# A change to a kernel

A Trainium2 kernel in Tile. Each change is traced through the code before it is run; then its result is given, and at the end why.

## The kernel

This version passes the check below. Parts that the changes do not touch are left out, as marked.

~~~python
import itertools
from contextlib import ExitStack
import concourse.bass as bass
import concourse.tile as tile
from concourse import mybir
from concourse.masks import make_identity
from concourse._compat import with_exitstack
F32 = mybir.dt.float32
BF16 = mybir.dt.bfloat16
FP8 = mybir.dt.float8e4
I32 = mybir.dt.int32
U8 = mybir.dt.uint8
# ... lines 13 to 15 left out
PSUM = bass.MemoryType.PSUM
P = 128
# ... lines 18 to 22 left out
def kernel_body(
# ... lines 24 to 38 left out
    e_bhh: bass.AP,
    n_wih: bass.AP,
    n_whh: bass.AP,
    n_bih: bass.AP,
    n_bhh: bass.AP,
    neigh_w: bass.AP,
    lin_w: bass.AP,
    out: bass.AP,
):
    nc = tc.nc
    N, F = x.shape
    NT = -(-N // P)
    FC = F // P
    HD = a1.shape[0] // 2
    H = F // HD
    K = gat_w.shape[0]
    GT = 4
    CB = 4
    W = GT * P
    CT = 32
# ... lines 59 to 70 stand in the diff
        return tc.tile_pool(name=name, bufs=bufs, reuse_waits="tile", **kw)
    const = ctx.enter_context(tc.tile_pool(name="const", bufs=1))
    xpool = ctx.enter_context(tc.tile_pool(name="xpool", bufs=1))
    small = ctx.enter_context(tc.tile_pool(name="small", bufs=4))
    dram = ctx.enter_context(tc.tile_pool(name="dram", bufs=1, space=bass.MemoryType.DRAM))
    ident = const.tile([P, P], F32, name="ident")
    make_identity(nc, ident)
    offdiag = const.tile([P, P], F32, name="offdiag")
    nc.vector.tensor_scalar(offdiag, ident, -1.0, 1.0, ALU.mult, ALU.add)
    offdiag_h = const.tile([P, P], BF16, name="offdiag_h")
    nc.vector.tensor_copy(offdiag_h, offdiag)
    neg_half = const.tile([P, 1], F32, name="neg_half")
    nc.gpsimd.memset(neg_half, -0.5)
# ... lines 84 to 103 stand in the diff
        mv = small.tile([P, 2], F32, tag="bn_mv", name="bn_mv", bufs=12)
        nc.vector.bn_aggr(mv[:n], bst[:n])
        rstd = small.tile([P, 1], F32, tag="bn_rs", name="bn_rs", bufs=12)
        nc.vector.tensor_scalar(rstd[:n], mv[:n, 1:2], EPS, None, ALU.add)
        nc.gpsimd.tensor_tensor(rstd[:n], rstd[:n], neg_half[:n], ALU.pow)
        return mv[:n, 0:1], rstd[:n]
    def layernorm(dst, src, n):
        mean, rs = moments(src, n)
        nc.vector.tensor_scalar(dst[:n], src[:n], mean, rs, ALU.subtract, ALU.mult)
    def transposed(ps, pool, src, n, tag):
        pt = ps.tile([P, 4, P], F32, tag="tr", name="tr")
        for f in range(FC):
            nc.tensor.transpose(pt[:, f, :n], src[:n, f * P : (f + 1) * P], ident[:n, :n])
        dst = pool.tile([P, FC, P], F32, tag=tag, name=tag)
        nc.scalar.copy(dst[:, :, :n], pt[:, :FC, :n])
        return dst
    def rows_of_columns(ps, dst, col, n):
        m = dst.shape[1]
        pt = ps.tile([P, 4, P], F32, tag="tr", name="tr")
# ... lines 123 to 132 left out
    def load_block(pool, lo, hi, b, bufs):
        c0, c1 = blocks[b]
        s = pool if bufs is None else pool.tile([P, CB, W], F32, tag="blk", name="blk", bufs=bufs)
        for t in range(lo, hi):
            n, at = sz(t), (t - lo) * P
            nc.sync.dma_start(s[:, : c1 - c0, at : at + n], adj_t[t, :, c0:c1, :n])
            if c0 <= t < c1:
                d = s[:, t - c0, at : at + n]
                nc.gpsimd.tensor_tensor(d, d, offdiag[:, :n], ALU.mult)
        return s
# ... lines 143 to 145 left out
    def weights(pool, name, w, queue=nc.sync):
        wt = pool.tile([P, w.shape[0] // P, w.shape[1]], F32, name=name)
        queue.dma_start(wt, w.rearrange("(c p) j -> p c j", p=P))
        return wt
    def layer2_end(ps, pool, lwn, t, y):
        n = sz(t)
        xt = transposed(ps, pool, y, n, "xt")
        pz = ps.tile([P, 2 * F], F32, tag="pz", name="pz")
        for f in range(FC):
            nc.tensor.matmul(pz[:n], xt[:, f, :n], lwn[:, f, :], start=(f == 0), stop=(f == FC - 1))
        nc.scalar.copy(h3[t][:n], pz[:n, F:])
        nc.vector.tensor_tensor(y[:n], y[:n], pz[:n, :F], ALU.add)
        nc.gpsimd.dma_start(y3_d[t], y[:n])
    def gru_columns(pool, b, bih, bhh):
        raw = pool.tile([P, 2, 3 * FC], F32, tag="braw", name="braw", bufs=2)
        for i, src in enumerate((bih, bhh)):
            nc.scalar.dma_start(raw[:, i], src.rearrange("(c p) -> p c", p=P))
        nc.vector.tensor_tensor(raw[:, 0, : 2 * FC], raw[:, 0, : 2 * FC], raw[:, 1, : 2 * FC], ALU.add)
        nc.vector.tensor_scalar(
            b[:, 0:2].rearrange("p a c -> p (a c)"), raw[:, 0, : 2 * FC], 0.5, None, ALU.mult
# ... lines 166 to 180 stand in the diff
        w = width(lo, hi)
        acc = [ps_s.tile([P, W], F32, tag="s", name="s") for f in range(FC)]
        for bi, (c0, c1) in enumerate(blocks):
            s = load_block(*((eblk, lo, hi, bi, 4) if loads % 5 else (early, lo, hi, bi, None)))
            loads += 1
            for c2 in range(c0, c1, 2):
                for f in range(FC):
                    for c in range(c2, min(c2 + 2, c1)):
                        nc.tensor.matmul(
                            acc[f][:, :w], xs[c][:, f * P : (f + 1) * P], s[:, c - c0, :w],
                            start=(c == 0), stop=(c == NT - 1),
                        )
                yield c2
        supt = eblk.tile([P, FC, W], F32, tag="supt", name="supt", bufs=2)
        for f in range(FC):
            nc.scalar.copy(supt[:, f, :w], acc[f][:, :w])
        edges.append((g, supt))
    uw = const.tile([P, FC, K], F32, name="uw")
    lwn_d = dram.tile([P, FC, 2 * F], F32, name="lwn_d")
    def load_lwn(pool):
        lwn = pool.tile([P, FC, 2 * F], F32, name="lwn", bufs=1)
        nc.sync.dma_start(lwn, lwn_d)
        return lwn
    b_edge, b_node = (const.tile([P, 4, FC], F32, name=f"bcol{i}") for i in range(2))
    negative = const.tile([P, NT], F32, name="negative")
    nc.gpsimd.memset(negative, 0.0)
    TILES = P // CT
# ... lines 208 to 220 left out
    if True:
# ... lines 222 to 230 left out
        if True:
            def load_fall(dst, g, queue):
                at, w = spans[g][0] * P, width(*spans[g])
                off = at - spans[g - g % 2][0] * P
                queue.dma_start(dst[:, :, off : off + w], bcast_rows(fall_d, at, w))
            def layer1_projection(pool, t):
                n = sz(t)
                xt = transposed(ps_t, pool, xs[t], n, "xt")
# ... lines 239 to 251 left out
                pf = ps_t.tile([P, 4, P], F32, tag="tr", name="pf")
# ... lines 253 to 261 left out
            with pool("l0", 2) as l0:
# ... lines 263 to 280 left out
                with pool("prep", side="right") as prep:
                    a1_b = prep.tile([P, 2 * HD], F32, name="a1_b")
                    nc.scalar.dma_start(a1_b, bcast(a1, 2 * HD))
                    for f in range(FC):
                        for s in range(2):
                            tmp = prep.tile([P, H, HD], F32, tag="t1", name="t1")
# ... lines 287 to 292 left out
                            at = s * (H + F)
                            nc.vector.tensor_reduce(w1_a[:, f, at : at + H], tmp, AX.X, ALU.add)
                    for k in range(K):
                        wk = weights(prep, f"wk{k}", gat_w[k], nc.scalar)
# ... lines 297 to 305 left out
                    accs = [ps_acc.tile([P, 512], F32, tag="acc", name="acc") for _ in range(ahead)]
# ... lines 307 to 324 left out
                    acc = ps_acc.tile([P, 512], F32, tag="acc", name="acc")
# ... lines 326 to 333 left out
                    for o in range(FC):
                        pt = ps_t.tile([P, 4, P], F32, tag="tr", name="pt")
# ... lines 336 to 338 left out
                    for i in range(FC):
                        pt = ps_m.tile([P, 2 * F], F32, tag="pm", name="pt")
# ... lines 341 to 354 left out
                for t in range(ahead + 1, NT):
                    s = load_strip(l0, t)
                    last, acc = acc, ps_acc.tile([P, 512], F32, tag="acc", name="acc")
# ... lines 358 to 364 left out
            if True:
                banks = [range(g, min(g + TILES, len(spans))) for g in range(0, len(spans), TILES)]
# ... lines 367 to 373 left out
                def edge_part(t, m):
                    for b, w, acc in zip(banks, bw, pu):
                        for j, g in enumerate(b):
                            at = spans[g][0] * P
# ... lines 378 to 381 left out
                def edge_logits(pool, rows):
                    evs = rows.tile([P, len(banks), W], F32, tag="supt", name="evs", bufs=2)
                    for b, w, acc in zip(banks, bw, pu):
                        full = len(b) * CT
                        parts = pool.tile([P, W], F32, tag="parts", name="parts")
                        nc.scalar.copy(parts[:full, :w], acc[:full, :w])
                        pe = ps_t.tile([P, 4, P], F32, tag="tr", name="pe").rearrange("p i q -> p (i q)")
                        nc.tensor.matmul(
                            pe[: K * TILES, :w], add_parts[:full].rearrange("p k j -> p (k j)"), parts[:full, :w],
                            start=True, stop=True,
                        )
                        ev = evs[: K * TILES, b.start // TILES]
                        nc.scalar.copy(ev[:, :w], pe[: K * TILES, :w])
                        nc.vector.scalar_tensor_tensor(ev[:, :w], ev[:, :w], ALPHA, ev[:, :w], ALU.mult, ALU.max)
                        pc = ps_t.tile([P, 4, P], F32, tag="tr", name="pc")
                        for i in range(w // P):
                            nc.tensor.transpose(
                                pc[:, i, : K * TILES], ev[:, i * P : (i + 1) * P], ident[: K * TILES, : K * TILES]
# ... lines 400 to 409 stand in the diff
                    at = (t - [lo for lo, hi in spans if hi > t][0]) * P
                    pt = ps_t.tile([P, 4, P], F32, tag="tr", name="tr")
                    for q in range(H // 2):
                        nc.tensor.transpose(pt[:n, q, :], sums[q][s][:, at : at + n], ident)
                    nc.tensor.transpose(pt[:n, H // 2, :], dens[s][:, at : at + n], ident)
                    nc.gpsimd.tensor_tensor(xs[t][:n], xs[t][:n], beta_b[:n], ALU.add)
                    yield
                    rden = small.tile([P, H // 2, 2], F32, tag="rdenh", name="rdenh")
                    totals = pt[:n, H // 2, :].rearrange("p (q i c) -> p q i c", i=2, c=CT)[:, :, :, CT - 1]
                    if s == 0:
                        nc.vector.reciprocal(rden[:n], totals)
                    else:
                        for q in range(H // 2):
                            nc.vector.reciprocal(rden[:n, q], totals[:, q ^ s])
                    o = pool.tile([P, F], F32, tag="o", name="o", bufs=len(ended))
                    nc.vector.tensor_tensor(
                        o[:n].rearrange("p (h d) -> p h d", d=HD),
                        pt[:n, : H // 2, :].rearrange("p q (i d) -> p (q i) d", d=HD),
                        rden[:n].rearrange("p q i -> p (q i)")[:, :, None].to_broadcast([n, H, HD]),
                        ALU.mult,
                    )
                    mean, rs = moments(o, n)
                    nc.vector.scalar_tensor_tensor(o[:n], o[:n], mean, gamma_b[:n], ALU.subtract, ALU.mult)
                    yield
                    nc.vector.scalar_tensor_tensor(o[:n], o[:n], rs, xs[t][:n], ALU.mult, ALU.add)
                    mean, rs = moments(o, n)
                    yield
                    nc.vector.tensor_scalar(xs[t][:n], o[:n], mean, rs, ALU.subtract, ALU.mult)
                def mask_row(m, t):
                    nc.scalar.copy(m[:, :N], mask[:, t, :])
# ... lines 440 to 448 stand in the diff
                    nc.vector.tensor_tensor(own, own, offdiag_h[:n, :n], ALU.mult)
                    pm = ps_t.tile([P, 4, P], F32, tag="tr", name="pm")
                    for f in range(FC):
                        nc.tensor.matmul(
                            pm[:n, 0, :K], xt[:, f, :n], uw[:, f, :], start=(f == 0), stop=(f == FC - 1)
                        )
                    u = small.tile([P, K], F32, tag="u", name="u")
                    nc.scalar.copy(u[:n], pm[:n, 0, :K])
                    left = u[:n]
                    for i in range(3):
                        part = u_parts[:n, t, i * K : (i + 1) * K]
                        split.tensor_copy(part, left)
                        if i < 2:
                            r = small.tile([P, K], F32, tag="u_left", name="u_left")
                            split.tensor_tensor(r[:n], left, part, ALU.subtract)
                            left = r[:n]
                    for _ in range(gap):
                        yield
# ... lines 467 to 480 left out
                for g in range(0, len(spans), 2):
                    segs = spans[g : g + 2]
                    at, w = segs[0][0] * P, width(segs[0][0], segs[-1][1])
                    if g >= 4:
                        falls.append(fallp.tile([P, H, 2 * W], F32, tag="fall_b", name="fall_b"))
# ... lines 486 to 490 left out
                    def step(c):
# ... lines 492 to 498 left out
                        if q == 1 and c % 2 == 0 and c // 2 < len(halves):
                            t = ended[c // 2][0]
                            rows = two_rows[t % 2]
# ... lines 502 to 507 left out
                    for q in range(H // 2):
                        acc = [ps_acc.tile([P, W], F32, tag="acc", name="acc") for _ in segs]
                        den = ps_acc.tile([P, W], F32, tag="acc", name="den")
# ... lines 511 to 539 left out
                        got = []
# ... lines 541 to 549 left out
                def more(n):
# ... lines 551 to 568 left out
                ends = [layer1_end(tail, *a) for a in ended]
# ... lines 570 to 581 left out
            pt = ps_t.tile([P, 4, P], F32, tag="tr", name="pl")
# ... lines 583 to 587 left out
    def gru_t(ps, pool, dst, xt_in, ht, w, wih, whh, b):
        for j in range(FC):
            got = {}
            for i, nm in enumerate(("r", "z", "h", "n")):
                lo = min(i, 2) * F + j * P
                terms = []
                if nm != "n":
                    terms += [(whh[:, f, lo : lo + P], ht[:, f, :w]) for f in range(FC)]
                if nm != "h":
                    terms += [(wih[:, f, lo : lo + P], xt_in[:, f, :w]) for f in range(FC)]
                g = ps.tile([P, W], F32, tag="gate", name="gate")
                for q, (lt, rt) in enumerate(terms):
                    nc.tensor.matmul(g[:, :w], lt, rt, start=(q == 0), stop=(q == len(terms) - 1))
                if nm == "n":
                    got[nm] = g
                else:
                    s = pool.tile([P, W], F32, tag=f"g_{nm}", name=f"g_{nm}")
                    nc.scalar.activation(
                        s[:, :w], g[:, :w], AF.Identity if nm == "h" else AF.Tanh,
                        scale=0.5, bias=b[:, i, j : j + 1],
                    )
                    got[nm] = s
            r, z, h, n = got["r"][:, :w], got["z"][:, :w], got["h"][:, :w], got["n"][:, :w]
            nc.vector.scalar_tensor_tensor(r, r, 1.0, h, ALU.add, ALU.mult)
            nc.vector.tensor_tensor(r, r, n, ALU.add)
            nc.scalar.activation(r, r, AF.Tanh, bias=b[:, 3, j : j + 1])
            nc.vector.tensor_tensor(h, ht[:, j, :w], r, ALU.subtract)
            nc.vector.scalar_tensor_tensor(z, z, 1.0, h, ALU.add, ALU.mult)
            nc.vector.scalar_tensor_tensor(dst[:, j, :w], z, 0.5, r, ALU.mult, ALU.add)
    def store_stats(ps, pool, lo, hi):
        at, w = lo * P, width(lo, hi)
        pt = ps.tile([P, 4, P], F32, tag="tr", name="pst")
        for t in range(lo, hi):
            n = sz(t)
            nc.tensor.transpose(
                pt[: 2 * K, t - lo, :n], st[:n, t].rearrange("p i k -> p (i k)"), ident[:n, :n]
# ... lines 624 to 630 stand in the diff
        with (
            pool("e_rows", side="right") as rows,
            pool("ps_e", 1, space=PSUM) as ps_e,
            pool("ps_g", 4, space=PSUM) as ps_g,
        ):
            nc.vector.reciprocal(rdeg, rdeg)
# ... lines 637 to 663 stand in the diff
                nc.vector.scalar_tensor_tensor(
                    dtmp[:n, :n], blk, 1.0, ident[:n, :n], ALU.mult, ALU.mult, accum_out=diag[:n, t : t + 1]
                )
                nc.vector.tensor_tensor(blk, blk, offdiag[:n, :n], ALU.mult)
                none = rows.tile([P, N], BF16, tag="none", name="none", bufs=2)
                nc.vector.tensor_scalar(none[:n], a[:n], 0.0, NEG_INF, ALU.is_equal, ALU.mult)
                for k in range(K):
                    z = rows.tile([P, N], F32, tag="z", name="z", bufs=3)
                    nc.vector.tensor_tensor_reduce(
                        out=z[:n], in0=e_b[:n, k, :], in1=none[:n], scale=-1.0, scalar=HIGHEST,
                        op0=ALU.add, op1=ALU.min, accum_out=st[:n, t, 0, k : k + 1],
                    )
                    den = small.tile([P, 1], F32, tag="den", name="den")
                    nc.scalar.activation(
                        z[:n], z[:n], AF.Exp, scale=-1.0, bias=st[:n, t, 0, k : k + 1], accum_out=den[:n]
# ... lines 679 to 801 stand in the diff
                n = sz(t)
                s = load_strip(l3, t)
                o = l3.tile([P, F], F32, tag="o", name="o")
                nc.sync.dma_start(o[:n], y3_d[t])
                acc = ps_3.tile([P, 512], F32, tag="acc", name="acc")
                strip_matmul(acc[:n, :F], s, n, lambda c: h3[c])
                nc.vector.scalar_tensor_tensor(
                    o[:n], acc[:n, :F], rdeg[:n, t : t + 1], o[:n], ALU.mult, ALU.add
                )
                layernorm(o, o, n)
                nc.gpsimd.dma_start(out[t * P : t * P + n, :], o[:n])
    layer3()
    def layer2_signed():
        TG = 4
        groups = [range(g, min(g + TG, NT)) for g in range(0, NT, TG)]
        stack = ExitStack()
        work = stack.enter_context(tc.tile_pool(name="work", bufs=2))
        keep = stack.enter_context(tc.tile_pool(name="l2keep", bufs=1))
        gwork = stack.enter_context(tc.tile_pool(name="gwork", bufs=1))
        ps_acc = stack.enter_context(tc.tile_pool(name="ps_acc", bufs=2, space=PSUM))
        ps_t = stack.enter_context(tc.tile_pool(name="ps_t", bufs=1, space=PSUM))
        ps_m = stack.enter_context(tc.tile_pool(name="ps_m", bufs=1, space=PSUM))
        edge_d = [dram.tile([sz(t), F], F32, name=f"edge{t}") for t in range(NT)]
        def attend(acc, p, n, rhs, ptp):
            for g in groups:
                pt = ps_t.tile([P, TG, P], F32, tag="tr", name="tr")
                sb = ptp.tile([P, TG, P], F32, tag="pt", name="pt", bufs=2)
# ... lines 829 to 835 left out
        def gru(pool, xt_in, ht, h, n, w):
            wih, whh, bias = w
            rz = ps_m.tile([P, 2 * F], F32, tag="rz", name="rz")
            nh = ps_m.tile([P, 2 * F], F32, tag="nh", name="nh")
            terms = [(xt_in[:, f, :n], wih[:, f, :]) for f in range(FC)]
# ... lines 841 to 864 left out
        def gru_weights(pool, wih, whh, bih, bhh):
            got = [weights(pool, "wih", wih), weights(pool, "whh", whh)]
            bias = pool.tile([P, 4 * F], F32, name="bias")
# ... lines 868 to 875 left out
        e_b = keep.tile([P, 2 * K, N], F32, name="e_b")
        with tc.tile_pool(name="l2u", bufs=1) as l2u:
            uvw = l2u.tile([P, FC, 4 * K], F32, name="uvw")
            for k in range(K):
                wk = weights(l2u, f"wk{k}", gat_w[k])
# ... lines 881 to 889 left out
            for t in range(NT):
                n = sz(t)
                xt = transposed(ps_t, work, xs[t], n, "xt")
                pm = ps_m.tile([P, 2 * F], F32, tag="rz", name="pm")
# ... lines 894 to 898 left out
        with tc.tile_pool(name="l2a", bufs=1) as l2a:
            w_edge = gru_weights(l2a, e_wih, e_whh, e_bih, e_bhh)
            for t in range(NT):
# ... lines 902 to 904 left out
                acc = ps_acc.tile([P, 512], F32, tag="acc", name="acc")
# ... lines 906 to 926 left out
                xt = transposed(ps_t, work, xs[t], n, "xt")
                g = gru(gwork, supt, xt, xs[t], n, w_edge)
                nc.sync.dma_start(edge_d[t], g[:n])
        with tc.tile_pool(name="l2b", bufs=1) as l2b:
            lwn = load_lwn(l2b)
            w_node = gru_weights(l2b, n_wih, n_whh, n_bih, n_bhh)
            wk = l2b.tile([P, K, FC, F], F32, name="wk")
# ... lines 934 to 954 left out
                ykt = gwork.tile([P, K, FC, P], F32, tag="ykt", name="ykt")
# ... lines 956 to 966 left out
                    acc = ps_acc.tile([P, 512], F32, tag="acc", name="acc")
# ... lines 968 to 970 left out
                    pt = ps_t.tile([P, TG, P], F32, tag="tr", name="tr")
# ... lines 972 to 1007 left out
def kernel(**inputs):
# ... lines 1009 to 1023 left out
    for name in _INS:
        a = _np.ascontiguousarray(given[name].T if name in _TRANSPOSED else given[name])
        arrays[f"in_{name}_dram"] = a
        args.append(
            nc.dram_tensor(f"in_{name}_dram", a.shape, _mybir.dt.from_np(a.dtype), kind="ExternalInput").ap()
        )
    args.append(nc.dram_tensor("out_0_dram", (n, f), F32, kind="ExternalOutput").ap())
# ... lines 1031 to 1034 left out
~~~

## The check

Each version is built for the chip and then run in the instruction-level simulator with its race detector on. The run must end, and the outputs must be finite and agree with the reference within bounds. A version can fail by a data race, a semaphore race, a deadlock, NaN or inf, wrong values, a read of memory that it has not written, or a refusal by the build. The simulator fills memory that was never written with NaN and refuses most reads of bytes that still belong to an earlier tile. Tile gives a tile its slot at its first write; tiles of one tag take their slots in the order in which the code first writes them, while other ready work may be reordered; a deadlock over slots is found when the kernel is built. The race detector takes semaphore waits and drains, with what follows from them, as order. Queue order serves between TensorE's matmuls and transposes, except in the row-tile case below; on another engine it does not order a compute instruction's write after an earlier compute instruction's read, whatever the distance. It also counts as data races, when nothing orders them, two engines on one PSUM bank and 32-partition quadrant, reads included; two matmuls from different row tiles of one tiling mode into one bank and quadrant; and two Pool instructions in which different Q7 cores both read or both write the same 16 partitions, the cores being counted from each operand's start partition. A wait on an engine's compute instruction covers its earlier compute instructions. Most reads of SBUF or PSUM bytes last written under another tensor's name are refused, padding included.

## Change 1, to the kernel above

~~~diff
--- before.py
+++ after.py
@@ -59,12 +59,20 @@
     sizes = [NT // -(-NT // GT) + (i < NT % -(-NT // GT)) for i in range(-(-NT // GT))]
     spans = [(sum(sizes[:i]), sum(sizes[: i + 1])) for i in range(len(sizes))]
     blocks = [(c, min(c + CB, NT)) for c in range(0, NT, CB)]
+    NH, MH = N // 2, NT // 2
+    units = [(a, min(W, NH - a)) for a in range(0, NH, W)]
     def sz(i):
         return min(P, N - i * P)
     def width(lo, hi):
         return min(hi * P, N) - lo * P
     def bcast(row, n):
         return bass.AP(tensor=row.tensor, offset=row.offset, ap=[[0, P], [1, n]])
+    def pieces(lo, w):
+        while w:
+            t, a = divmod(lo, P)
+            b = min(P, a + w)
+            yield t, a, b
+            lo, w = lo + b - a, w - (b - a)
     def bcast_rows(d, lo, n):
         return bass.AP(tensor=d.tensor, offset=d.offset + lo, ap=[[0, P], [d.shape[1], d.shape[0]], [1, n]])
     def pool(name, bufs=1, **kw):
@@ -84,20 +92,25 @@
     xs = [xpool.tile([P, F], F32, name=f"x{t}") for t in range(NT)]
     nc.gpsimd.memset(xs[NT - 1], 0.0)
     turn = xpool.tile([P, NT * F], F32, name="turn")
-    x0 = h3 = [turn[:, t * F : (t + 1) * F] for t in range(NT)]
+    x0 = [turn[:, t * F : (t + 1) * F] for t in range(NT)]
+    ends_at = [max(u for u, (a, w) in enumerate(units) for h in range(2) for p in pieces(h * NH + a, w) if p[0] == t) for t in range(NT)]
+    by_end = sorted(range(NT), key=lambda t: ends_at[t])
+    h3 = [turn[:, by_end.index(t) * F : (by_end.index(t) + 1) * F] for t in range(NT)]
     nc.gpsimd.memset(x0[NT - 1], 0.0)
     row = turn[:, NT * F - N :]
     early = row[:, : CB * W].rearrange("p (c w) -> p c w", w=W)
     row2 = turn[:, :N]
     fall_d = dram.tile([H, N], F32, name="fall_d")
-    st_d = dram.tile([2 * K, N], F32, name="st_d")
+    st_d = [dram.tile([2 * K, 2, W], F32, name=f"st_{u}") for u in range(len(units))]
+    e_d = dram.tile([K, N], F32, name="e_d")
     y3_d = [dram.tile([sz(t), F], F32, name=f"y3_{t}") for t in range(NT)]
-    xt_d = [dram.tile([P, FC, W], F32, name=f"xt_{g}") for g in range(len(spans))]
+    xt_d = dram.tile([P, FC, N], F32, name="xt_d")
+    edge_d = dram.tile([P, FC, N], F32, name="edge_d")
     rdeg = xpool.tile([P, NT], F32, name="rdeg")
     nc.gpsimd.memset(rdeg, 1.0)
     diag = xpool.tile([P, NT], F32, name="diag")
     st = xpool.tile([P, NT, 2, K], F32, name="st")
-    e_col = xpool.tile([P, NT, K], F32, name="e_col")
+    e_neg = xpool.tile([P, NT, K], F32, name="e_neg")
     def moments(src, n):
         bst = small.tile([P, 6], F32, tag="bn_st", name="bn_st")
         nc.vector.bn_stats(bst[:n], src[:n])
@@ -166,15 +179,12 @@
         )
         nc.vector.tensor_scalar(b[:, 2], raw[:, 1, 2 * FC :], 0.5, None, ALU.mult)
         nc.vector.tensor_copy(b[:, 3], raw[:, 0, 2 * FC :])
-    def load_xt(pool, g):
-        w = width(*spans[g])
-        dst = pool.tile([P, FC, W], F32, tag="xt2", name="xt2")
-        nc.sync.dma_start(dst[:, :, :w], xt_d[g][:, :, :w])
+    def load_columns(pool, d, lo, w, tag, bufs=1):
+        dst = pool.tile([P, FC, W], F32, tag=tag, name=tag, bufs=bufs)
+        nc.sync.dma_start(dst[:, :, :w], d[:, :, lo : lo + w])
         return dst
-    edge_d = [dram.tile([P, FC, W], F32, name=f"edget{g}") for g in range(len(spans))]
     loads = 0
     edges = []
-    e_rows = {}
     def edge_sums(eblk, ps_s, g):
         nonlocal loads
         lo, hi = spans[g]
@@ -400,10 +410,12 @@
                             )
                         for j, g in enumerate(b):
                             lo, hi = spans[g]
-                            e_rows[g] = (ev, j)
-                            nc.vector.tensor_copy(
-                                e_col[:, lo:hi, :],
+                            gw = width(lo, hi)
+                            nc.gpsimd.dma_start(e_d[:, lo * P : lo * P + gw], ev[j : K * TILES : TILES, :gw])
+                            nc.vector.tensor_scalar(
+                                e_neg[:, lo:hi, :],
                                 pc[:, : hi - lo, : K * TILES].rearrange("p i (k j) -> p i k j", j=TILES)[:, :, :, j],
+                                -1.0, None, ALU.mult,
                             )
                 def layer1_end(pool, t, s, sums, dens):
                     n = sz(t)
@@ -440,9 +452,7 @@
                 def layer1_logits(pool, t, m, fill, split, gap):
                     n = sz(t)
                     xt = transposed(ps_t, pool, xs[t], n, "xt")
-                    g = [hi > t for _, hi in spans].index(True)
-                    at = (t - spans[g][0]) * P
-                    nc.gpsimd.dma_start(xt_d[g][:, :, at : at + n], xt[:, :, :n])
+                    nc.gpsimd.dma_start(xt_d[:, :, t * P : t * P + n], xt[:, :, :n])
                     fill(m, t)
                     yield
                     own = m[:n, t * P : t * P + n]
@@ -624,7 +634,12 @@
             )
         sr = pool.tile([2 * K, W], F32, tag="sr", name="sr")
         nc.scalar.copy(sr[:, :w], pt.rearrange("p t n -> p (t n)")[: 2 * K, :w])
-        nc.gpsimd.dma_start(st_d[:, at : at + w], sr[:, :w])
+        for u, (a, uw) in enumerate(units):
+            for h in range(2):
+                c0, c1 = max(at, h * NH + a), min(at + w, h * NH + a + uw)
+                if c0 < c1:
+                    off = c0 - h * NH - a
+                    nc.gpsimd.dma_start(st_d[u][:, h, off : off + c1 - c0], sr[:, c0 - at : c1 - at])
     for s in (fall_stack, mask_stack, m_stack, ps_t_stack):
         s.close()
     with pool("e_work") as ework:
@@ -637,27 +652,19 @@
             wih, whh = weights(ework, "wih", e_wih), weights(ework, "whh", e_whh)
             e_b = rows.tile([P, K, N], F32, name="e_b")
             for k in range(K):
-                for g, (lo, hi) in enumerate(spans):
-                    at, w = lo * P, width(lo, hi)
-                    ev, j = e_rows[g]
-                    r = k * TILES + j
-                    pb = ps_g.tile([P, W], F32, tag="gate", name="pb")
-                    nc.tensor.matmul(
-                        pb[:, :w], ident[: K * TILES, r : r + 1].to_broadcast([K * TILES, P]), ev[:, :w],
-                        start=True, stop=True,
-                    )
-                    if k == 0 and g % 2:
-                        nc.vector.tensor_copy(e_b[:, k, at : at + w], pb[:, :w])
-                    else:
-                        nc.scalar.copy(e_b[:, k, at : at + w], pb[:, :w])
+                nc.scalar.dma_start(e_b[:, k], bcast(e_d[k], N))
             for _ in ahead:
                 pass
-            def row_stats(t):
+            order = sorted(range(NT), key=lambda t: (
+                min(u for u, (a, w) in enumerate(units) for h in range(2) for p in pieces(h * NH + a, w) if p[0] == t), t
+            ))
+            def row_stats(i):
+                t = order[i]
                 n = sz(t)
                 a = row2
-                if t % 2:
+                if i % 2:
                     a = rows.tile([P, N], F32, tag="arow", name="arow")
-                if t:
+                if i:
                     load_row(nc.gpsimd, a, t)
                 blk = a[:n, t * P : t * P + n]
                 dtmp = rows.tile([P, P], F32, tag="dtmp", name="dtmp")
@@ -679,123 +686,270 @@
                     )
                     nc.vector.reciprocal(st[:n, t, 1, k : k + 1], den[:n])
             def edge(g, supt, xt):
-                w = width(*spans[g])
+                at, w = spans[g][0] * P, width(*spans[g])
                 yt = ework.tile([P, FC, W], F32, tag="yt", name="yt")
                 gru_t(ps_g, ework, yt, supt, xt, w, wih, whh, b_edge)
-                nc.scalar.dma_start(edge_d[g][:, :, :w], yt[:, :, :w])
+                nc.scalar.dma_start(edge_d[:, :, at : at + w], yt[:, :, :w])
+            stored = 0
+            def store_rows(done):
+                nonlocal stored
+                while stored < done:
+                    n = 1
+                    while n < 4 and stored + n < done and order[stored + n] == order[stored] + n:
+                        n += 1
+                    store_stats(ps_e, rows, order[stored], order[stored] + n)
+                    stored += n
             for g, (lo, hi) in enumerate(spans):
-                for t in range(lo, hi):
-                    row_stats(t)
+                for i in range(lo, hi):
+                    row_stats(i)
                 last = g + 1 == len(spans)
                 if last:
-                    for i in range(g):
-                        store_stats(ps_e, rows, *spans[i])
-                    edges[-1] += (load_xt(ework, g),)
+                    store_rows(lo)
+                    edges[-1] += (load_columns(ework, xt_d, lo * P, width(lo, hi), "xt2", 2),)
                 else:
                     for c in edge_sums(eblk, ps_s, g + 1):
                         if c == CB * (CB - 1):
-                            edges[-1] += (load_xt(ework, g),)
+                            edges[-1] += (load_columns(ework, xt_d, lo * P, width(lo, hi), "xt2", 2),)
                 edge(*edges.pop(0))
-            store_stats(ps_e, rows, *spans[-1])
+            store_rows(NT)
     eblk_stack.close()
     with (
-        pool("n_first", side="right") as nfirst,
-        pool("n_work") as nwork,
-        pool("ps_a", 4, space=PSUM) as ps_a,
-        pool("ps_n", 1, space=PSUM) as ps_n,
-        pool("ps_g", 2, space=PSUM) as ps_g,
+        pool("n_right", side="right") as nright,
+        pool("n_left") as nleft,
+        ExitStack() as ps_stack,
     ):
-        def load_stats(lo, w):
-            st_b = nfirst.tile([P, 2 * K, W], F32, tag="st_b", name="st_b", bufs=2)
-            nc.sync.dma_start(st_b[:, :, :w], bcast_rows(st_d, lo * P, w))
-            return st_b
+        banks = ps_stack.enter_context(pool("ps_f", 1, space=PSUM, side="right"))
+        ps_a = ps_stack.enter_context(pool("ps_a", 1, space=PSUM))
+        node_w = lwn = None
+        loaded = 0
+        def bank():
+            return banks.tile([P, W], F32, tag="bank", name="bank")
+        def load_stats(u, k, i):
+            w = units[u][1]
+            dst = nleft.tile([P, 2, W], F32, tag=f"st{i}", name=f"st{i}", bufs=2 - i)
+            d = st_d[u][i * K + k]
+            src = bass.AP(tensor=d.tensor, offset=d.offset, ap=[[0, P], [W, 2], [1, w]])
+            nc.sync.dma_start(dst[:, :, :w], src)
+            return dst
+        def load_blocks(u, c):
+            nonlocal loaded
+            a, w = units[u]
+            if loaded % 3 == 2:
+                s = turn[:, NT * F - 4 * w :].rearrange("p (m h w) -> p m h w", m=2, h=2)
+            else:
+                s = nleft.tile([P, 2, 2, W], F32, tag="blk", name="blk", bufs=2)
+            loaded += 1
+            for h in range(2):
+                at = 0
+                for t, lo, hi in pieces(h * NH + a, w):
+                    nc.sync.dma_start(s[:, :, h, at : at + hi - lo], adj_t[t, :, c : NT : MH, lo:hi])
+                    if t % MH == c:
+                        d = s[:, t // MH, h, at : at + hi - lo]
+                        nc.gpsimd.tensor_tensor(d, d, offdiag[:, lo:hi], ALU.mult)
+                    at += hi - lo
+            return s
+        st_k = load_stats(0, 0, 0)
+        ts = []
+        def x_sums(c):
+            tt = nleft.tile([P, 4, P], F32, name=f"xq{c}")
+            b11, b12 = xs[c][:, :P], xs[c][:, P:]
+            b21, b22 = xs[c + MH][:, :P], xs[c + MH][:, P:]
+            nc.gpsimd.tensor_tensor(tt[:, 0], b12, b11, ALU.subtract)
+            nc.gpsimd.tensor_tensor(tt[:, 1], b22, tt[:, 0], ALU.subtract)
+            nc.gpsimd.tensor_tensor(tt[:, 2], b12, b22, ALU.subtract)
+            nc.gpsimd.tensor_tensor(tt[:, 3], b21, tt[:, 1], ALU.subtract)
+            ts.append(tt)
         def load_weights():
-            wih, whh = weights(nwork, "wih", n_wih), weights(nwork, "whh", n_whh)
+            wih, whh = weights(nleft, "wih", n_wih), weights(nleft, "whh", n_whh)
             nonlocal lwn
-            lwn = load_lwn(nwork)
-            wk = nwork.tile([P, K, FC, F], F32, name="wk")
+            lwn = load_lwn(nleft)
+            wk = nleft.tile([P, K, FC, F], F32, name="wk")
             for k in range(K):
                 nc.sync.dma_start(wk[:, k], gat_w[k].rearrange("(c p) j -> p c j", p=P))
             return wih, whh, wk
-        def node(g, ykt):
-            lo, hi = spans[g]
-            w = width(lo, hi)
-            wih, whh, wk = node_w
-            yt = nwork.tile([P, FC, W], F32, tag="yt", name="yt")
-            est = nwork.tile([P, FC, W], F32, tag="est", name="est")
-            et = nwork.tile([P, FC, W], F32, tag="et", name="et")
-            nc.sync.dma_start(et[:, :, :w], edge_d[g][:, :, :w])
+        def project(k, y, est, w):
+            for h in range(2):
+                for j in range(FC):
+                    pw = bank()
+                    for f in range(FC):
+                        nc.tensor.matmul(
+                            pw[:, :w], node_w[2][:, k, f, j * P : (j + 1) * P], y[:, f, h, :w],
+                            start=(f == 0), stop=(f == FC - 1),
+                        )
+                    e = est[h][:, j, :w]
+                    if k == 0:
+                        nc.scalar.mul(e, pw[:, :w], 1.0 / K)
+                    else:
+                        nc.vector.scalar_tensor_tensor(e, pw[:, :w], 1.0 / K, e, ALU.mult, ALU.add)
+                    yield
+        def cell(est, xt, yt, w):
+            wih, whh, _ = node_w
             for j in range(FC):
-                pw = ps_g.tile([P, W], F32, tag="gate", name="gate")
-                for i in range(K * FC):
-                    k, f = divmod(i, FC)
-                    nc.tensor.matmul(
-                        pw[:, :w], wk[:, k, f, j * P : (j + 1) * P], ykt[:, k, f, :w],
-                        start=(i == 0), stop=(i == K * FC - 1),
-                    )
-                nc.scalar.mul(est[:, j, :w], pw[:, :w], 1.0 / K)
-            xt = load_xt(nwork, g)
-            gru_t(ps_g, nwork, yt, est, xt, w, wih, whh, b_node)
-            nc.vector.tensor_tensor(yt[:, :, :w], yt[:, :, :w], et[:, :, :w], ALU.add)
-            return yt
-        def node_rows(t, at, yt):
+                got = {}
+                for i, nm in ((0, "r"), (2, "h"), (3, "n"), (1, "z")):
+                    lo = min(i, 2) * F + j * P
+                    terms = []
+                    if nm != "n":
+                        terms += [(whh[:, f, lo : lo + P], xt[:, f, :w]) for f in range(FC)]
+                    if nm != "h":
+                        terms += [(wih[:, f, lo : lo + P], est[:, f, :w]) for f in range(FC)]
+                    g = bank()
+                    for q, (lt, rt) in enumerate(terms):
+                        nc.tensor.matmul(g[:, :w], lt, rt, start=(q == 0), stop=(q == len(terms) - 1))
+                    if nm == "n":
+                        nc.scalar.activation(yt[:, j, :w], g[:, :w], AF.Identity, bias=b_node[:, 3, j : j + 1])
+                    else:
+                        s = nleft.tile([P, W], F32, tag=f"g_{nm}", name=f"g_{nm}")
+                        nc.scalar.activation(
+                            s[:, :w], g[:, :w], AF.Identity if nm == "h" else AF.Tanh,
+                            scale=0.5, bias=b_node[:, i, j : j + 1],
+                        )
+                        got[nm] = s
+                    yield
+                r, z, h, n = got["r"][:, :w], got["z"][:, :w], got["h"][:, :w], yt[:, j, :w]
+                nc.vector.scalar_tensor_tensor(r, r, 1.0, h, ALU.add, ALU.mult)
+                nc.vector.tensor_tensor(r, r, n, ALU.add)
+                nc.scalar.activation(r, r, AF.Tanh)
+                nc.vector.tensor_tensor(h, xt[:, j, :w], r, ALU.subtract)
+                nc.vector.scalar_tensor_tensor(z, z, 1.0, h, ALU.add, ALU.mult)
+                nc.vector.scalar_tensor_tensor(n, z, 0.5, r, ALU.mult, ALU.add)
+        shared = {}
+        def node_rows(t, src):
             n = sz(t)
-            pt = ps_n.tile([P, 4, P], F32, tag="tr", name="tr")
+            pt = bank()
             for f in range(FC):
-                nc.tensor.transpose(pt[:n, f, :], yt[:, f, at : at + n], ident)
-            y = nwork.tile([P, F], F32, tag="y", name="y", bufs=2)
+                nc.tensor.transpose(pt[:n, f * P : (f + 1) * P], src[:, f, :n], ident)
+            y = nleft.tile([P, F], F32, tag="y", name="y", bufs=3)
             nc.vector.scalar_tensor_tensor(
-                y[:n], pt[:n, :FC, :].rearrange("p f q -> p (f q)"), diag[:n, t : t + 1], xs[t][:n],
-                ALU.mult, ALU.add,
+                y[:n], pt[:n, :F], diag[:n, t : t + 1], xs[t][:n], ALU.mult, ALU.add,
             )
             layernorm(y, y, n)
             return t, y
-        def node_ends(last):
-            lo, hi = spans[last[0]]
-            yt = node(*last)
-            y = None
-            for t in range(lo, hi):
-                done, y = y, node_rows(t, (t - lo) * P, yt)
-                if done:
-                    layer2_end(ps_n, nwork, lwn, *done)
-                yield
-            layer2_end(ps_n, nwork, lwn, *y)
-        last = node_w = lwn = ends = None
-        for g, (lo, hi) in enumerate(spans):
-            w = width(lo, hi)
-            st_b = load_stats(lo, w)
-            blks = {}
+        def rows_turned(t, y):
+            n = sz(t)
+            pt = bank()
+            for f in range(FC):
+                nc.tensor.transpose(pt[:, f * P : f * P + n], y[:n, f * P : (f + 1) * P], ident[:n, :n])
+            xt = nleft.tile([P, FC, P], F32, tag="xt", name="xt", bufs=2)
+            nc.scalar.copy(xt[:, :, :n], pt.rearrange("p (f q) -> p f q", q=P)[:, :FC, :n])
+            return t, y, xt
+        def rows_end(t, y, xt):
+            n = sz(t)
+            pz = bank()
+            for f in range(FC):
+                nc.tensor.matmul(pz[:n], xt[:, f, :n], lwn[:, f, :], start=(f == 0), stop=(f == FC - 1))
+            nc.scalar.copy(h3[t][:n], pz[:n, F:])
+            nc.vector.tensor_tensor(y[:n], y[:n], pz[:n, :F], ALU.add)
+            nc.gpsimd.dma_start(y3_d[t], y[:n])
+        def node(u, est):
+            a, w = units[u]
+            nxt = None
+            for h in range(2):
+                lo = h * NH + a
+                xt, et = nxt or [load_columns(nleft, d, lo, w, tag) for d, tag in ((xt_d, "xt2"), (edge_d, "et"))]
+                yt = nleft.tile([P, FC, W], F32, tag="yt", name="yt")
+                yield from cell(est[h], xt, yt, w)
+                nc.vector.tensor_tensor(yt[:, :, :w], yt[:, :, :w], et[:, :, :w], ALU.add)
+                tiles, at = [], 0
+                for t, c0, c1 in pieces(lo, w):
+                    src = yt[:, :, at : at + c1 - c0]
+                    at += c1 - c0
+                    if c1 - c0 < sz(t):
+                        first = t not in shared
+                        if first:
+                            shared[t] = nleft.tile([P, FC, P], F32, name=f"yt{t}")
+                        nc.gpsimd.tensor_copy(shared[t][:, :, c0:c1], src)
+                        if first:
+                            continue
+                        src = shared[t]
+                    tiles.append((t, src))
+                got, turned = [], []
+                for i in range(len(tiles) + 2):
+                    if i < len(tiles):
+                        got.append(node_rows(*tiles[i]))
+                        yield
+                    if i >= 2:
+                        rows_end(*turned[i - 2])
+                        yield
+                    if 0 < i <= len(tiles):
+                        turned.append(rows_turned(*got[i - 1]))
+                        yield
+                    if i == 1 and h == 0:
+                        nxt = [load_columns(nleft, d, NH + a, w, tag) for d, tag in ((xt_d, "xt2"), (edge_d, "et"))]
+        urgent, later = [], []
+        def between():
+            for q in (urgent, later):
+                while q:
+                    if next(q[0], q) is not q:
+                        return
+                    q.pop(0)
+        for u, (_, w) in enumerate(units):
+            est = [nleft.tile([P, FC, W], F32, tag="est", name="est", bufs=3) for h in range(2)]
             for k in range(K):
-                acc = [ps_a.tile([P, W], F32, tag="acc", name="acc") for f in range(FC)]
-                for bi, (c0, c1) in enumerate(blocks):
-                    if k == 0:
-                        blks[bi] = load_block(nfirst, lo, hi, bi, 8)
-                    for c in range(c0, c1):
-                        p = nwork.tile([P, W], F32, tag="p", name="p", bufs=5)
-                        nc.vector.tensor_scalar(
-                            p[:, :w], st_b[:, k, :w], e_col[:, c, k : k + 1], 0.0, ALU.add, ALU.min
+                m1 = ps_a.tile([P, W], F32, tag="m1", name="m1")
+                m26, m75, m43 = (ps_a.tile([P, 2, W], F32, tag=nm, name=nm) for nm in ("m26", "m75", "m43"))
+                for c in range(MH):
+                    if u == 0 and k == 0:
+                        x_sums(c)
+                    blk = load_blocks(u, c)
+                    pa = []
+                    for i in range(2):
+                        p = nright.tile([P, 2, W], F32, tag=f"p{i}", name=f"p{i}", bufs=3)
+                        at = c + i * MH
+                        nc.scalar.activation(
+                            p[:, :, :w], st_k[:, :, :w], AF.Relu, scale=-1.0, bias=e_neg[:, at, k : k + 1]
                         )
-                        nc.scalar.activation(p[:, :w], p[:, :w], AF.Exp)
-                        nc.vector.tensor_tensor(p[:, :w], p[:, :w], blks[bi][:, c - c0, :w], ALU.mult)
-                        for f in range(FC):
-                            nc.tensor.matmul(
-                                acc[f][:, :w], xs[c][:, f * P : (f + 1) * P], p[:, :w],
-                                start=(c == 0), stop=(c == NT - 1),
-                            )
-                    if k == 1 and ends:
-                        next(ends, None)
-                if k == 0:
-                    if last:
-                        ends = node_ends(last)
-                        next(ends)
-                    else:
+                        nc.scalar.activation(p[:, :, :w], p[:, :, :w], AF.Exp, scale=-1.0)
+                        nc.vector.tensor_tensor(p[:, :, :w], p[:, :, :w], blk[:, i, :, :w], ALU.mult)
+                        pa += [p[:, 0, :w], p[:, 1, :w]]
+                    a11, a21, a12, a22 = pa
+                    s = nright.tile([P, 3, W], F32, tag="s", name="s", bufs=2)
+                    s1, s2, s4 = (s[:, i, :w] for i in range(3))
+                    nc.vector.tensor_tensor(s1, a21, a22, ALU.add)
+                    nc.vector.tensor_tensor(a21, a21, a11, ALU.subtract)
+                    nc.vector.tensor_tensor(s2, s1, a11, ALU.subtract)
+                    nc.vector.tensor_tensor(s4, a12, s2, ALU.subtract)
+                    tt = ts[c]
+                    for i, (dst, lt, rt) in enumerate((
+                        (m1, xs[c][:, :P], a11),
+                        (m26[:, 0], xs[c + MH][:, :P], a12),
+                        (m75[:, 0], tt[:, 2], a21),
+                        (m75[:, 1], tt[:, 0], s1),
+                        (m26[:, 1], tt[:, 1], s2),
+                        (m43[:, 0], tt[:, 3], a22),
+                        (m43[:, 1], xs[c + MH][:, P:], s4),
+                    )):
+                        nc.tensor.matmul(dst[:, :w], lt, rt, start=(c == 0), stop=(c == MH - 1))
+                        if i in (2, 5):
+                            between()
+                    if u == 0 and k == 0 and c == 2:
                         node_w = load_weights()
-                    ykt = nwork.tile([P, K, FC, W], F32, tag="ykt", name="ykt")
+                    if c == MH - 3:
+                        rz = load_stats(u, k, 1)
+                        more = (u, k + 1) if k + 1 < K else (u + 1, 0)
+                        if more[0] < len(units):
+                            st_k2 = load_stats(*more, 0)
+                st_k = st_k2
+                t1 = nleft.tile([P, W], F32, tag="m1s", name="m1s")
+                nc.scalar.copy(t1[:, :w], m1[:, :w])
+                y = nleft.tile([P, FC, 2, W], F32, tag="yk", name="yk")
+                yq = y.rearrange("p f h w -> p (f h) w")[:, :, :w]
+                nc.vector.tensor_tensor(
+                    yq[:, 0::3], t1[:, None, :w].to_broadcast([P, 2, w]), m26[:, :, :w], ALU.add
+                )
+                nc.vector.tensor_tensor(
+                    yq[:, 1:3], yq[:, 3:4].to_broadcast([P, 2, w]), m75[:, :, :w], ALU.add
+                )
+                nc.vector.tensor_tensor(yq[:, 3], yq[:, 1], m75[:, 1, :w], ALU.add)
+                nc.vector.tensor_tensor(yq[:, 1:3], yq[:, 1:3], m43[:, :, :w], ALU.add)
                 for f in range(FC):
-                    nc.vector.tensor_tensor(ykt[:, k, f, :w], acc[f][:, :w], st_b[:, K + k, :w], ALU.mult)
-            last = (g, ykt)
-        for _ in node_ends(last):
-            pass
+                    nc.vector.tensor_tensor(y[:, f, :, :w], y[:, f, :, :w], rz[:, :, :w], ALU.mult)
+                urgent.append(project(k, y, est, w))
+            later.append(node(u, est))
+        ps_stack.close()
+        banks = ps_stack.enter_context(pool("ps_end", 8, space=PSUM))
+        while urgent or later:
+            between()
     def layer3():
         with pool("l3", 2, side="right") as l3, pool("ps_3", 3, space=PSUM) as ps_3:
             for t in range(NT):
~~~

### Trace

1. The diff, in order.
   - Helpers: `NH`, `MH`, `units` and `pieces` are added.
   - `turn`: `h3` becomes a permutation of its slots.
   - DRAM: `st_d` is one tile per unit; `e_d` is new; `xt_d` and `edge_d` become single tiles of width N.
   - `e_col` becomes `e_neg`, and `load_xt` becomes `load_columns`.
   - `edge_logits`: a DMA to `e_d` replaces `e_rows`.
   - `store_stats`: its stores are cut by unit.
   - Edge phase: `e_b` is loaded by DMA, `row_stats` follows `order`, and `store_rows` is added.
   - Node phase: rewritten with seven products per chunk. PSUM tags are `bank`, `m1`, `m26`, `m75`, `m43`; SBUF tags are `st0/1`, `blk`, `p0/1`, `s`, `yk`, `est`, `yt` and others. Two generator queues are drained through `between()`.

2. Sizes. N is not printed. Layout hints (six spans of at most four tiles, a partial last tile) fit N = 2708, which is used as the worked example: NT 22, MH 11, NH 1354, units (0,512), (512,512), (1024,330). F = 256 gives FC 2, and K = 2 is taken. An odd NT would make `c : NT : MH` yield three entries for c = 0; nothing printed shows an odd NT.

3. `e_d`: does every byte get written? `ev[j : K * TILES : TILES, :gw]` takes rows j, j+4, which are the old `r = k * TILES + j`. The spans cover 0..N. The partition step stands in dim 0 of a DMA, where the Trainium skill puts the partition of an SBUF-side pattern. The later `bcast(e_d[k], N)` reads row k, written under the same tile. Closed. `e_neg` is the old copy times -1, with one PSUM input.

4. `row_stats(i)`: order is 0-3, 10-14, 4-7, 15-18, 8, 9, 19-21. Tile 0 is always first, so `if i:` still skips exactly the row that was loaded beforehand. `store_rows` cuts runs at 3|10 and at four tiles. Only tile 21 is short and it ends its run, so the flattened `[: 2 * K, :w]` is contiguous and written.

5. `st_d` coverage: tile 10 holds columns 1280..1407. Unit 2 h=0 takes 1280..1353 at off 256; unit 0 h=1 takes 1354..1407 at off 0. `load_stats` reads `[[0, P], [W, 2], [1, w]]` at row `i * K + k`, only the w written columns. `uw` is local to `store_stats`, so the const tile is not disturbed.

6. The exponent: Relu(-st + e_neg) = max(-(st+e),0) = -min(st+e,0), then Exp with scale -1. This equals the old value.

7. The seven products. From `pa`, a11 = p0 h0, a21 = p0 h1, a12 = p1 h0, a22 = p1 h1. `s1` is taken before a21 is overwritten by a21-a11. s2 = s1-a11, s4 = a12-s2. tt0 = b12-b11, tt1 = b22-tt0, tt2 = b12-b22, tt3 = b21-tt1. In Winograd's scheme m75[0] = (-S3)(-T3) = M7, m43[0] = -M4, m43[1] = M3.
   - yq0 = M1+M2 = C11 and yq3 = M1+M6.
   - yq1 = yq3+M7 and yq2 = yq3+M5; then yq3 = yq1+M5 = C22.
   - Last, yq1 -= M4 gives C21, and yq2 += M3 gives C12.

   `y` is laid out (f h), so yq1 is f=0, h=1 = C21. Signs and places agree.

8. PSUM. `bank` 1 + `m1` 1 + three tags of two banks = 8. Each accumulation group has its own 2 KiB bank, so the Trainium skill's warning that one `first_mm` clears another group's bits in the same bank does not bite. The DVE combines read one PSUM tensor each. M1 is first copied to `m1s`, which avoids the skill's case of two PSUM inputs.

9. Does any generator hold a `bank` tile over a yield? `project` and `cell` evacuate before `yield`; `node_rows`, `rows_turned` and `rows_end` each finish with theirs. So a bufs=1 slot always has its readers already traced, and `ps_stack.close()` leaves none live.

10. `est` with bufs=3: could a first write wait for a reader traced later? Unit 0 has slots 0, 1; unit 1 has 2, 0; unit 2 has 1, 2. There are 22 `between()` calls per k.
    - Unit 1, k=0: 4 calls go to project(0,1), 18 to node(0). Its first cell ends reading est(0)[0] after 8. project(1,0) runs in the next k, so slot 0 is free.
    - node(0) totals 20+17 = 37 steps: 18 in unit 1 k=0, 18 in k=1, one in unit 2. Unit 2 k=0 then gives 17 steps to node(1), past its 8 cell steps. Then project(2,0) wants slots 1 and 2, both free.

    No cycle is found.

11. Other rotating tags. `yk` (1): project needs 4 of the 22 calls. `y` (3): step i writes y_i while i-1 and i-2 live; `rows_end(i-2)` precedes y_{i+1}. `xt` (2) likewise. `xt2`/`et` reload at i == 1, after the cell and the add are traced. `st0` (2) holds current and next; `st1` (1) is read at each k's end, before the next load.

12. `turn` as a third block buffer: can a load destroy a live h3? Unit 1 loads from column 5632-2048 = 3584; h3 of unit 0 ends at 7*256 = 1792. Unit 2 loads from 5632-1320 = 4312; at most 15 tiles have ended by then, up to 3840. The last unit's node runs after all loads are traced. Tile 21 stays in slot 21, whose padding rows hold written, finite data; the lines of `strip_matmul` are left out.

13. Blocks: the contraction tile is c + m*MH, so t % MH == c with m = t // MH selects the diagonal, and `offdiag[:, lo:hi]` matches the columns. `pieces(1354,512)` gives 54+3*128+74 = 512 columns, so `s[..., :w]` is filled. Shared tiles 10, 14 and 18 each get exactly two pieces. Padded rows of tile 21 meet zero rows of `xs[21]`; the products cancel algebraically for finite p.

14. The GRU cell: `AF.Identity` with `b_node[:, 3]` puts the bias on n, then Tanh has none; the sum is the same. Final `n = 0.5*z + r` lands in `yt`. `node_w` is set at c == 2 of the first k, before the first `project`.

15. Space: `n_left` comes to about 118 KiB, `n_right` to 36, `xs` and `turn` to 44, plus a few KiB of small tiles: somewhat above 200 of about 208. Some constants stand on left-out lines and the value of K is not printed, so no exact total can be formed. This is the main remaining doubt.

16. Forecast: no fault was found. The riskiest new access is the block load into the tail of `turn` beside h3 writes, closed by `by_end` and by the last `node` running after the loop. If it fails, the space refusal is likeliest, then a slot deadlock.

Verdict before the run: it passes the check (chance of passing: 77 in 100).

### Result

The version passed the check. It also gave the right result on a Trainium2 chip.

## Why change 1 passed

A near version deadlocked:

~~~text
DeadlockException: Deadlock detected!
Tile t1_6268 (needed by I-6269, InstTensorCopy from kernel.py::930) is waiting for a slot of tag 't1' (without tag= or offset=, a tile's tag is its name) of pool 'n_left' (bufs=1); all of that tag's slots are held by t1_5920.
Tile p0_6397 (needed by I-6398, InstActivation from kernel.py::898) is waiting for a slot of tag 'p0' (without tag= or offset=, a tile's tag is its name) of pool 'n_right' (bufs=3); all of that tag's slots are held by p0_6292, p0_6330, p0_6368.
[cut]
~~~

From that version to this one (the hunks that bear on the fault; 3 others are left out):

~~~diff
--- before.py
+++ after.py
@@ -751,5 +752,5 @@
         ts = []
         def x_sums(c):
-            tt = nleft.tile([P, 4, P], F32, name=f"t{c}")
+            tt = nleft.tile([P, 4, P], F32, name=f"xq{c}")
             b11, b12 = xs[c][:, :P], xs[c][:, P:]
             b21, b22 = xs[c + MH][:, :P], xs[c + MH][:, P:]
@@ -927,5 +931,5 @@
                             st_k2 = load_stats(*more, 0)
                 st_k = st_k2
-                t1 = nleft.tile([P, W], F32, tag="t1", name="t1")
+                t1 = nleft.tile([P, W], F32, tag="m1s", name="m1s")
                 nc.scalar.copy(t1[:, :w], m1[:, :w])
                 y = nleft.tile([P, FC, 2, W], F32, tag="yk", name="yk")
~~~

The easiest place to break is tag naming in `n_left`. A tile without `tag=` or `offset=` takes its name as tag, as the message states, and that pool has bufs=1. `x_sums` makes `name=f"xq{c}"`, one tile per chunk, and every unit and k reads them through `tt = ts[c]`. The M1 copy uses `tag="m1s"`. No other tag printed for `n_left` equals either, so each has its own slot.

The near version named them `f"t{c}"` and `tag="t1"`. For c = 1 both ask for the one slot of `t1`. The message says t1_6268 waits while t1_5920 holds it; the holder is likely the c = 1 operand tile. It stays live because the next k's matmuls read it. Those matmuls must first open new `m26`, `m75` and `m43`, which wait for the combines that read the old ones; the combines need the copy of M1, and that copy is what waits for `t1`. The blocked `p0_6397`, with all three `p0` slots held, is likely the back-up behind the stalled matmuls. The three other hunks are not printed; they are given as not bearing on the fault. Either rename alone would part the tags; that is not run.

The trace in hindsight. The forecast of a pass was right, but steps 9 to 11 test rotating slots without comparing default tags from names such as `xq{c}` with explicit ones, which is where the near version deadlocked. Recounted and agreeing: 8 banks in step 8; 20 + 17 = 37 steps of node(0) in step 10; 3584, 1792, 4312 and 3840 in step 12; 118 and 36 KiB in step 15. Step 2's N, NT and K are guesses from layout hints, and steps 12, 13 and 15 lean on left-out lines. The result settles the open doubts of steps 15 and 16: the space is accepted and no slot deadlock arises at the real sizes.

To carry over. When a change adds tiles with numbered names and no tag to a bufs=1 pool, expand the names and compare them with every explicit tag of that pool, above all where the numbered tiles stay live across the loop.
